# Graph attention layer then graph aggregation layer, each with residual normalisation

A Trainium2 kernel in raw Bass, and a series of changes to it. Each change is traced through the code, then its result is given.

The sync engine loads x, the tensor engine transposes it and multiplies it by `wq` into the `acc` banks, and the vector engine copies the results into `wh` and the score columns. Eight products of `wh` with the exponential columns are split into fp16 high and low parts in `factors`. The tensor engine packs adjacency tiles into bit words, the vector engine unpacks them into masks combined with scores from the scalar engine, and matmuls of masks and factors accumulate in `acc`. The gpsimd, scalar and vector engines finish softmax, ELU, residual and normalisation for each group of 256 rows, and a second layer then reuses the stored words. Every cross-engine order, and many orders inside one engine, rest on explicit semaphore waits.

## The inputs

The reference program's inputs, by name, type and shape:

~~~text
x: float32 [8192, 128]
adj: int32 [8192, 8192]
L0_gnn_W: float32 [128, 128]
L0_gnn_a: float32 [256, 1]
L1_gnn_weight: float32 [256, 128]
L1_gnn_bias: float32 [128]
~~~

## The kernel

This version passes the check below. Parts that the changes do not touch are left out, as marked.

~~~python
from contextlib import ExitStack
import concourse.bass as bass
from concourse import mybir
ALU = mybir.AluOpType
ACT = mybir.ActivationFunctionType
AX = mybir.AxisListType
F32 = mybir.dt.float32
BF16 = mybir.dt.bfloat16
F16 = mybir.dt.float16
F8 = mybir.dt.float8e4
U16 = mybir.dt.uint16
I32 = mybir.dt.int32
P = 128
BITS = 16
WPT = P // BITS
TPG = 2
GROUP = TPG * P
WPG = TPG * WPT
UNIT = 16
HALF = 8
MASK_SLOTS = 8
EDGE_SLOTS = 4
EDGES = 0x4040
BIG = 2.0 ** 88
X_SCALE = 2.0 ** 11
E_SCALE = 2.0 ** 14
F8_ONE = 2.0 ** -9
WIDEST = 10.0
MASKED = 9e15
ADJ_SLOTS = 2
RING_1 = 4
EPS = 1e-5
ALPHA = 0.2
def adj_resnorm_kernel(nc, x, adj, w0, a0, w1, b1, consts, out):
    N, F = x.shape
    NG = N // GROUP
    NJ = N // P
    UPG = NJ // UNIT
    FD = F + 1
    ROW = 2 * FD
    XB = 4
    NX = NJ // XB
    COLS = UNIT * P
    WPU = UNIT * WPG
    s_dram = nc.dram_tensor("s_and_t", [2 * NJ, P], F32, kind="Internal").ap()
    wh_dram = nc.dram_tensor("wh_rows", [N, F], F32, kind="Internal").ap()
    x1_dram = nc.dram_tensor("x1_rows", [N, F], F32, kind="Internal").ap()
    parts_dram = nc.dram_tensor("x1_parts", [N, ROW], F16, kind="Internal").ap()
    ctx = ExitStack()
    with ctx:
        def sb(name, shape, dt):
            return ctx.enter_context(nc.sbuf_tensor(name, shape, dt))
        def sem(name):
            return ctx.enter_context(nc.semaphore(name))
# ... lines 55 to 89 left out
        exp_in = part_sums[:, :, 0:F]
        wh = words[:, NG // 2:, :].rearrange("p g w -> p (g w)").bitcast(F32)[:, 0:NJ * F]\
            .rearrange("p (j f) -> p j f", f=F)
        early = words[:, 2:NG // 2, :].rearrange("p g w -> p (g w)").bitcast(F32)
        sizes, at, early_of = dict(product=3 * UNIT * F, wq=F + 2, w_turn=P, a_sb=2,
                                   s_turn=P, sum_xb=P), 0, {}
        for name, size in sizes.items():
            early_of[name] = early[:, at:at + size]
            at += size
        early_products = early_of["product"].rearrange("p (k j f) -> p k j f", k=3, f=F)
        late_product = edge_ring[:, 2:4, :, :].rearrange("p s j r -> p (s j r)").bitcast(F32)\
            .rearrange("p (j f) -> p j f", f=F)
        product = [early_products[:, k, :, :] if k < 3 else late_product for k in (0, 1, 2, 3, 0, 1, 2, 0)]
        x_in = factors[:, 1, :, :].rearrange("p j r -> p (j r)").bitcast(F32)[:, 0:NJ * F]\
            .rearrange("p (k j f) -> p k j f", k=NX, f=F)
        x_t = early_products[:, 2, 0:2 * XB, :].rearrange("p (k j) f -> p k (j f)", k=2)
        wq, w_turn, a_sb, s_turn, sum_xb = (early_of[n] for n in ("wq", "w_turn", "a_sb", "s_turn", "sum_xb"))
        ring_1 = adj_ring[:, :, :, :].rearrange("p s t c -> p (s t c)").bitcast(U16)[:, 0:RING_1 * UNIT * P]\
            .rearrange("p (s j r) -> p s j r", s=RING_1, j=UNIT)
        ring_1_bytes = ring_1.bitcast(F8)
        turned = level_ring[:, 0, :, :].rearrange("p j r -> p (j r)").bitcast(F32)[:, 0:2 * TPG * P]
        acc = [ctx.enter_context(nc.psum_tensor(f"acc{k}", [P, 512], F32)) for k in range(2 * TPG)]
        pack_ps = [ctx.enter_context(nc.psum_tensor(f"pack_ps{k}", [P, 512], F32)) for k in range(2)]
        turn_ps = [ctx.enter_context(nc.psum_tensor(f"turn_ps{k}", [P, 512], F32)) for k in range(2)]
        consts_in, w0_in, a0_in, w1_in, bias_in = (sem(n) for n in "consts_in w0_in a0_in w1_in bias_in".split())
        x_in_sem = [sem(f"x_in{k}") for k in range(NX // 2)]
        adj_in = [sem("adj_in0"), sem("adj_in1")]
        s_row_in = [sem("s_row_in0"), sem("s_row_in1")]
        rows_in, rows1_in = sem("rows_in"), sem("rows1_in")
        parts_in = [sem(f"parts_in{k}") for k in range(NJ // HALF)]
        s_out, x1_out, parts_out, y_out = (sem(n) for n in "s_out x1_out parts_out y_out".split())
        pack_w_ok, ones_ok, half_ok, tail_ok = (sem(n) for n in "pack_w_ok ones_ok half_ok tail_ok".split())
        w0_turned, w_turn_ok, wa_made, wa_ok = (sem(n) for n in "w0_turned w_turn_ok wa_made wa_ok".split())
        x_turned, x_t_ok, wh_made, wh_ok, top_ok = (sem(n) for n in "x_turned x_t_ok wh_made wh_ok top_ok".split())
        s_turned, s_turn_ok, sum_x_ok, sum_xb_ok = (sem(n) for n in "s_turned s_turn_ok sum_x_ok sum_xb_ok".split())
        mean_made, mean_ok, one_row_ok = (sem(n) for n in "mean_made mean_ok one_row_ok".split())
        t_top_ok, t_max_ok, wh_one_ok, wh_max_ok = (sem(n) for n in "t_top_ok t_max_ok wh_one_ok wh_max_ok".split())
        neg_ok, y_ok_col, uy_ok, exp_cols_ok, t_big_ok = (sem(n) for n in "neg_ok y_col_ok uy_ok exp_cols_ok t_big_ok".split())
        guard_ok, inv_ok, scale_ok, den_ok, den_hi_ok = (sem(n) for n in "guard_ok inv_ok scale_ok den_ok den_hi_ok".split())
        ef_ok, product_ok, product_dve_ok, high_ok, e_low_ok, f_low_ok = (
            sem(n) for n in "ef_ok product_ok product_dve_ok high_ok e_low_ok f_low_ok".split())
        packed, words_ok, unpacked = (sem(n) for n in "packed words_ok unpacked".split())
        score_ok, mask_ok, mask_used, acc_done, neg_ready = (sem(n) for n in "score_ok mask_ok mask_used acc_done neg_ready".split())
        slot_free, masks_there, sums_read = (sem(n) for n in "slot_free masks_there sums_read".split())
        pos_copied, neg_added, nd_ok, flag_ok, full_ok, inv_den_ok, hidden_ok, exp_in_ok, exp_ok, elu_ok = (
            sem(n) for n in "pos_copied neg_added nd_ok flag_ok full_ok inv_den_ok hidden_ok exp_in_ok exp_ok elu_ok".split())
        y_ok, stats_ok, mv_ok, var_ok, rstd_ok, minus_ok, shift_ok, x1_ok, high_part, low_part = (
            sem(n) for n in "y_ok stats_ok mv_ok var_ok rstd_ok minus_ok shift_ok x1_ok high_part low_part".split())
        fill_ok, relu_ok, scaled_ok = sem("fill_ok"), sem("relu_ok"), sem("scaled_ok")
        (low_ok, spread_ok, wide_ok, wh_saved, wh_out, w_t_in, w_wh_in, w_adj_in, w_x_in, w_stored, w_parts_in, w_step,
# ... lines 140 to 168 left out
        HC = N // 2
# ... lines 170 to 173 left out
        def is_wide(eng):
            eng.wait_ge(wide_ok, 1)
            return eng.value_load(wide_flag[0:1, 0:1], min_val=0, max_val=1)
        block = ctx.enter_context(nc.Block())
        @block.sync
        def _(sp):
            def load_adj(g, c):
                sp.wait_ge(packed, UPG * g + c + 1)
                sp.dma_start(adj_ring[:, c % ADJ_SLOTS, :, :], adj_tiles[g, :, :, c * COLS:(c + 1) * COLS])\
                    .then_inc(adj_in[c % ADJ_SLOTS], 16)
            def load_s(g, slot):
                sp.dma_start(s_row[:, slot, :], s_rows[g, :].partition_broadcast(P)).then_inc(s_row_in[slot], 16)
            def store_x1(g):
                sp.wait_ge(x1_ok, TPG * (g + 1))
                sp.dma_start(x1_rows[g], rows_y[:, :, :]).then_inc(x1_out, 16)
                sp.wait_ge(low_part, g + 1)
                sp.dma_start(parts_rows[g], parts[:, :, :]).then_inc(parts_out, 16)
            def load_x(g, first=False):
                if not first:
                    sp.wait_ge(y_ok, g)
                sp.dma_start(rows_x[:, :, :], x_rows[g]).then_inc(rows_in, 16)
# ... lines 195 to 198 left out
            for k in range(NX // 2):
                sp.dma_start(x_in[:, 2 * k:2 * k + 2].rearrange("p k j f -> p (k j) f"),
                             x_tiles[:, 2 * XB * k:2 * XB * (k + 1), :]).then_inc(x_in_sem[k], 16)
            load_adj(0, 0)
            load_adj(0, 1)
# ... lines 204 to 218 left out
            def group(g, slot, first=False, adj_next=True, s_next=True):
                if adj_next:
                    for c in range(UPG):
                        load_adj(g + 1, c)
                if not first:
                    store_x1(g - 1)
                    load_x(g)
                if s_next:
                    sp.wait_ge(score_ok, 8 * (g + 1))
                    load_s(g + 2, slot)
# ... lines 229 to 234 left out
            GPH = HALF // TPG
# ... lines 236 to 246 left out
            def wide_loads(i):
                sp.wait_ge(w_max, i + 1)
                sp.dma_start(adj_all, adj_rows[i]).then_inc(w_adj_in, 16)
                sp.wait_ge(w_y, i + 1)
                sp.dma_start(rows_x[:, 0, :], x_tile[i]).then_inc(w_x_in, 16)
            with sp.If(wide > 0):
                for k in range(NJ // HALF):
                    sp.wait_ge(parts_in[k], 16)
                sp.wait_ge(mask1_ok, UPG)
                sp.sem_inc(w_max, 1)
                sp.sem_inc(w_y, 1)
# ... lines 258 to 266 left out
                sp.wait_ge(w_stored, 32 * (NJ + 1))
                sp.dma_start(factors[:, 0, :, :], parts_tiles).then_inc(w_parts_in, 16)
            def rows_1(g):
                sp.dma_start(rows_x[:, :, :], x1_rows[g]).then_inc(rows1_in, 16)
            def store_1(g):
                sp.wait_ge(out_ok, TPG * (g + 1))
                sp.dma_start(out_rows[g], rows_y[:, :, :]).then_inc(y_out, 16)
# ... lines 274 to 280 left out
            sp.wait_ge(y_out, 16 * NG)
        @block.gpsimd
        def _(pool):
            pool.memset(minus_half, -0.5).then_inc(half_ok, 1)
            pool.wait_ge(t_top_ok, 1)
            pool.wait_ge(low_ok, 2)
            pool.partition_all_reduce(top_low[:, 2:4], top_low[:, 0:2], P, bass.bass_isa.ReduceOp.max).then_inc(t_max_ok, 1)
            pool.wait_ge(wh_one_ok, 1)
            pool.partition_all_reduce(wh_max, wh_one, P, bass.bass_isa.ReduceOp.max).then_inc(wh_max_ok, 1)
            def make_product(n, slot_free=None):
                c, k = n // 2, n % 2
                js = slice(c * UNIT, (c + 1) * UNIT)
                if slot_free is not None:
                    pool.wait_ge(slot_free, 1)
                pool.tensor_tensor(product[n], wh[:, js, :],
                                   (e_col, f_col)[k][:, js].unsqueeze(2).to_broadcast([P, UNIT, F]), ALU.mult)\
                    .then_inc(product_ok, 1)
            pool.wait_ge(ef_ok, 2)
            make_product(2)
            make_product(3)
            make_product(4, e_low_ok)
            make_product(5, f_low_ok)
            def inverse_deviation(n, mv_sem, var_sem, rstd_sem):
                pool.wait_ge(half_ok, 1)
                pool.wait_ge(mv_sem, n)
                pool.tensor_scalar(var_eps, mv[:, :, 1], EPS, None, ALU.add).then_inc(var_sem, TPG)
                pool.wait_ge(var_sem, n)
                pool.tensor_tensor(rstd, var_eps, minus_half, ALU.pow).then_inc(rstd_sem, TPG)
            def softmax_rows(g):
                pool.wait_ge(half_ok, 1)
                pool.wait_ge(neg_added, TPG * (g + 1))
                pool.tensor_tensor(nd, nd, row_sums[:, :, FD:ROW], ALU.add).then_inc(nd_ok, 1)
                for b in range(TPG):
                    pool.wait_ge(mean_ok, 1)
# ... lines 315 to 317 left out
                pool.wait_ge(fill_ok, TPG * (g + 1))
                pool.tensor_tensor(nd, nd, part_sums[:, :, 0:FD], ALU.add).then_inc(full_ok, 1)
                for b in range(TPG):
                    pool.wait_ge(half_ok, 1)
# ... lines 322 to 325 left out
                pool.wait_ge(hidden_ok, TPG * (g + 1))
                pool.tensor_scalar(exp_in, hidden, 0.0, None, ALU.min).then_inc(exp_in_ok, 1)
                pool.wait_ge(half_ok, 1)
                pool.wait_ge(exp_in_ok, g + 1)
                pool.tensor_scalar(hidden, hidden, 0.0, -1.0, ALU.max, ALU.add).then_inc(relu_ok, 1)
            def elu_and_residual(g, first=False):
                pool.wait_ge(relu_ok, g + 1)
                pool.wait_ge(exp_ok, g + 1)
                pool.tensor_tensor(hidden, hidden, exp_in, ALU.add).then_inc(elu_ok, 1)
                pool.wait_ge(elu_ok, g + 1)
                pool.wait_ge(rows_in, 16 * (g + 1))
                if not first:
                    pool.wait_ge(x1_out, 16 * g)
                pool.tensor_tensor(rows_y[:, :, :], hidden, rows_x[:, :, :], ALU.add).then_inc(y_ok, 1)
            def scale_and_shift(g):
                inverse_deviation(TPG * (g + 1), mv_ok, var_ok, rstd_ok)
                pool.tensor_scalar(minus_mean, mv[:, :, 0], -1.0, None, ALU.mult).then_inc(minus_ok, TPG)
                pool.wait_ge(minus_ok, TPG * (g + 1))
                pool.wait_ge(rstd_ok, TPG * (g + 1))
                pool.tensor_tensor(shift, minus_mean, rstd, ALU.mult).then_inc(shift_ok, TPG)
            def low_parts(g):
                pool.wait_ge(half_ok, 1)
                pool.wait_ge(x1_ok, TPG * (g + 1))
                pool.tensor_scalar(scaled, rows_y[:, :, :], X_SCALE, None, ALU.mult).then_inc(scaled_ok, 1)
                pool.wait_ge(scaled_ok, g + 1)
                pool.wait_ge(high_part, g + 1)
                pool.tensor_tensor(parts[:, :, FD:FD + F], scaled, parts[:, :, 0:F], ALU.subtract).then_inc(low_part, 1)
            def output_0(g, first=False):
                softmax_rows(g)
                elu_and_residual(g, first)
                scale_and_shift(g)
                low_parts(g)
# ... lines 358 to 368 left out
        def _(act):
            act.wait_ge(consts_in, 16)
            act.activation(pack_w[:, :], consts_sb[:, P:P + WPT], ACT.Copy).then_inc(pack_w_ok, 1)
            act.wait_ge(w0_turned, 1)
            act.activation(w_turn, turn_ps[0][:, 0:P], ACT.Copy).then_inc(w_turn_ok, 1)
            act.wait_ge(wa_made, 1)
            act.activation(wq[:, F:F + 2], turn_ps[1][:, 0:2], ACT.Copy).then_inc(wa_ok, 1)
            def copy_turned(k):
                act.wait_ge(x_turned, k + 1)
                if k >= 2:
                    act.wait_ge(wh_made, k - 1)
                act.activation(x_t[:, k % 2, :], turn_ps[k % 2][:, :], ACT.Copy, accum_out=x_sums[:, k:k + 1])\
                    .then_inc(x_t_ok, 1)
            def copy_words(g, c):
                act.wait_ge(packed, UPG * g + c + 1 + ADJ_SLOTS)
                act.activation(words[:, g, c * WPU:(c + 1) * WPU], pack_ps[c % 2][:, 0:WPU], ACT.Copy)\
                    .then_inc(words_ok, 1)
            copy_turned(0)
            for k in range(1, NX):
                copy_turned(k)
            act.wait_ge(s_turned, 1)
            act.activation(s_turn, turn_ps[0][:, 0:P], ACT.Copy).then_inc(s_turn_ok, 1)
            copy_words(0, 0)
            copy_words(0, 1)
            act.wait_ge(neg_ok, 2)
            act.activation(e_col, t_col, ACT.Exp, bias=neg_t).then_inc(exp_cols_ok, 1)
            act.activation(f_col, t_col, ACT.Exp, bias=neg_ft, scale=ALPHA).then_inc(exp_cols_ok, 1)
            act.wait_ge(t_big_ok, 1)
            def scores(g, slot, h, first=False):
                if not (first and h < MASK_SLOTS):
                    act.wait_ge(mask_used, 8 * g + h + 1)
                    act.sem_inc(slot_free, 1)
                for j in range(HALF):
                    a = act.activation(level_bytes[:, h % MASK_SLOTS, j, :, :], s_halves[:, slot, :, :], ACT.Relu,
                                       bias=t_big[:, h * HALF + j:h * HALF + j + 1], scale=-BIG,
                                       saturate=False)
                a.then_inc(score_ok, 1)
            def copy_positive(g, first=False):
                if not first:
                    act.wait_ge(elu_ok, g)
                for b in range(TPG):
                    act.wait_ge(acc_done, 3 * g + 2 * b + 1)
                    act.activation(part_sums[:, b, :], acc[2 * b][:, 0:ROW], ACT.Copy,
                                   scale=u_col[:, bass.ds(TPG * g + b, 1)]).then_inc(pos_copied, 1)
            def exponential(g):
                act.wait_ge(exp_in_ok, g + 1)
                act.activation(exp_in, exp_in, ACT.Exp).then_inc(exp_ok, 1)
            def high_parts(g, first=False):
                act.wait_ge(x1_ok, TPG * (g + 1))
                if first:
                    act.wait_ge(tail_ok, 2)
                else:
                    act.wait_ge(parts_out, 16 * g)
                act.activation(parts[:, :, 0:F], rows_y[:, :, :], ACT.Copy, scale=X_SCALE).then_inc(high_part, 1)
            def next_words(g, c, last=False):
                if not (last and c >= 2):
                    copy_words(g + c // 2, (c + 2) % UPG)
            def normalise(g, first=False):
                act.wait_ge(shift_ok, TPG * (g + 1))
                if not first:
                    act.wait_ge(low_part, g)
                for b in range(TPG):
                    act.activation(rows_y[:, b, :], rows_y[:, b, :], ACT.Identity, bias=shift[:, b:b + 1],
                                   scale=rstd[:, b:b + 1]).then_inc(x1_ok, 1)
            def group(g, slot, loads, second=False, last=False):
                act.wait_ge(s_row_in[slot], 16 * loads)
                for h in range(8):
                    scores(g, slot, h)
                    if second and h == UPG + 1:
                        act.wait_ge(wh_saved, 1)
                        act.wait_ge(e_low_ok, UPG)
                        act.wait_ge(f_low_ok, UPG)
                    if h % 2:
                        next_words(g, h // 2, last)
                    if h == 2:
                        copy_positive(g - 1, second)
                    if h == 4:
                        exponential(g - 1)
                    if h == 6:
                        normalise(g - 1, second)
                    if h == 7:
                        high_parts(g - 1, second)
            for c in range(UPG):
                for k in range(2):
                    if c == 0 or c == UPG - 1:
                        act.wait_ge(product_dve_ok, (0 if c == 0 else 2) + k + 1)
                    else:
                        act.wait_ge(product_ok, 2 * (c - 1) + k + 1)
                    act.activation(factors[:, k, c * UNIT:(c + 1) * UNIT, 0:F], product[2 * c + k], ACT.Copy)\
                        .then_inc(high_ok, 1)
                if c == 0:
                    act.wait_ge(s_row_in[0], 16)
                for h in (2 * c, 2 * c + 1):
                    scores(0, 0, h, True)
                if c == 0:
                    act.wait_ge(uy_ok, 2)
                    act.activation(u_col, uy_col, ACT.Exp).then_inc(exp_cols_ok, 1)
                    act.activation(v_col, vy_col, ACT.Exp).then_inc(exp_cols_ok, 1)
# ... lines 467 to 477 left out
            with act.If(is_wide(act) > 0):
                with act.Fori(0, NJ) as i:
# ... lines 480 to 483 left out
                    for q in range(NX):
                        act.wait_ge(w_turned, NX * i + q + 1)
                        act.wait_ge(w_sum, NX * i + q + 1)
                        act.activation(prob_t[q % 2], turn_ps[q % 2][:, :], ACT.Copy).then_inc(w_copied, 1)
                    act.wait_ge(w_elu_in, i + 1)
                    act.activation(mean_row[:, 0:F], mean_row[:, 0:F], ACT.Exp).then_inc(w_elu, 1)
                    act.wait_ge(w_x1, i + 1)
                    act.activation(parts[:, 0, 0:F], rows_y[:, 0, :], ACT.Copy, scale=X_SCALE).then_inc(w_high, 1)
            def copy_sums(g, first=False):
                if first:
                    act.wait_ge(elu_ok, NG)
                else:
                    act.wait_ge(nd1_ok, g)
                act.wait_ge(acc1_done, g + 1)
                act.activation(part_sums[:, 0, :], acc[0][:, 0:ROW], ACT.Copy).then_inc(copied1, 1)
                act.wait_ge(mask1_used, UPG * (g + 1) + RING_1)
                act.activation(part_sums[:, 1, :], acc[1][:, 0:ROW], ACT.Copy).then_inc(copied1, 1)
            def copy_turned_1(g, first=False):
                act.wait_ge(turned1, g + 1)
                if not first:
                    act.wait_ge(proj1_ok, g)
                act.activation(turned, turn_ps[0][:, :], ACT.Copy).then_inc(turned1_ok, 1)
            copy_sums(0, True)
            copy_turned_1(0, True)
# ... lines 508 to 511 left out
        def _(pe):
# ... lines 513 to 522 left out
            def turn_x(k):
                if k % 2 == 0:
                    pe.wait_ge(x_in_sem[k // 2], 16)
                if k >= 2:
                    pe.wait_ge(x_t_ok, k - 1)
                for j in range(XB):
                    m = pe.transpose(turn_ps[k % 2][:, j * P:(j + 1) * P], x_in[:, k, j, :], ident)
                m.then_inc(x_turned, 1)
            def make_wh(k):
                pe.wait_ge(x_t_ok, k + 1)
                if k >= 2:
                    pe.wait_ge(wh_ok, k - 1)
                for j in range(XB):
                    o = (j % 2) * (F + 2)
                    m = pe.matmul(acc[2 * (k % 2) + j // 2][:, o:o + F + 2], x_t[:, k % 2, j * P:(j + 1) * P], wq,
                                  start=True, stop=True)
                m.then_inc(wh_made, 1)
            def packable(g, c, first=False):
                pe.wait_ge(adj_in[c % ADJ_SLOTS], 16 * (UPG // ADJ_SLOTS * g + c // ADJ_SLOTS + 1))
                if not first:
                    pe.wait_ge(words_ok, UPG * g + c - 1)
            def pack(c):
                for j in range(UNIT):
                    for t in range(TPG):
                        low_bytes = adj_ring[:, c % ADJ_SLOTS, t, j * P:(j + 1) * P].bitcast(F8)\
                            .rearrange("p (c b) -> p c b", b=4)[:, :, 0]
                        words_t = pack_ps[c % 2][:, j * WPG:(j + 1) * WPG].rearrange("p (w t) -> p w t", t=TPG)[:, :, t]
                        m = pe.matmul(words_t, low_bytes, pack_w[:, :], start=True, stop=True)
                m.then_inc(packed, 1)
            turn_x(0)
            for k in range(NX):
# ... lines 554 to 556 left out
                if k == NX - 2:
                    pe.wait_ge(pack_w_ok, 1)
                    packable(0, 0, first=True)
                    pack(0)
            pe.wait_ge(wh_ok, NX)
            pe.transpose(turn_ps[0][:, 0:P], cols[:, 0:2, :].rearrange("p k j -> p (k j)"), ident).then_inc(s_turned, 1)
            packable(0, 1, first=True)
# ... lines 564 to 569 left out
            def multiply(g, h, factors_in=False, first=False):
                pe.wait_ge(mask_ok, 8 * g + h + 1)
                pe.sem_inc(masks_there, 1)
                for a in range(2 * TPG):
                    b, neg = a // 2, a % 2
                    if factors_in and a < 2:
                        pe.wait_ge((e_low_ok, f_low_ok)[neg], h // 2 + 1)
                    if h == 0 and not first:
                        pe.wait_ge(neg_added if neg else pos_copied, TPG * (g - 1) + b + 1)
                        pe.sem_inc(sums_read, 1)
                    for j in range(HALF):
# ... lines 581 to 588 left out
            def group(g, first=False, last=False):
                for c in range(UPG):
                    for h in (2 * c, 2 * c + 1):
                        if h % 2 and not last:
                            packable(g + 1, c)
                        multiply(g, h, first and h % 2 == 0, first)
                    if not last:
                        pack(c)
# ... lines 597 to 601 left out
            with pe.If(is_wide(pe) > 0):
# ... lines 603 to 605 left out
                def wide_turn(i, q):
                    pe.wait_ge(w_copied, NX * i + q + 1)
                    for j in range(XB):
                        tile = prob[q // (NX // 2)][:, (XB * (q % (NX // 2)) + j) * P:(XB * (q % (NX // 2)) + j + 1) * P]
                        m = pe.transpose(turn_ps[q % 2][:, j * P:(j + 1) * P], tile, ident)
                    m.then_inc(w_turned, 1)
                pe.sem_inc(w_copied, 2)
                with pe.Fori(0, NJ) as i:
                    pe.wait_ge(w_exp, 2 * i + 2)
                    pe.wait_ge(w_hidden, i + 1)
                    for q in range(NX):
                        wide_turn(i, q)
                        pe.wait_ge(w_copied, NX * i + q + 3)
                        for j in range(XB):
                            m = pe.matmul(acc[0][:, 0:F], prob_t[q % 2][:, j * P:(j + 1) * P], wh_all[:, XB * q + j, :],
                                          start=(q == 0 and j == 0), stop=(q == NX - 1 and j == XB - 1))
                        m.then_inc(w_sum, 1)
                pe.wait_ge(w_parts_in, 16)
                pe.wait_ge(w_masks, UPG)
            def multiply_1(g, c, first=False):
                pe.wait_ge(mask1_ok, UPG * g + c + 1)
                pe.sem_inc(masks_there, 1)
                for b in range(TPG):
                    if c == 0 and first:
                        pe.wait_ge(neg_added if b else pos_copied, TPG * (NG - 1) + 1)
                    elif c == 0:
                        pe.wait_ge(copied1, TPG * (g - 1) + b + 1)
# ... lines 633 to 642 left out
            def turn_rows(g, first=False):
                pe.wait_ge(mean1_ok, TPG * (g + 1))
                pe.wait_ge(rows1_in, 16 * (g + 1))
                if not first:
                    pe.wait_ge(turned1_ok, g)
                for k, rows in enumerate((hidden, rows_x)):
                    for b in range(TPG):
                        m = pe.transpose(turn_ps[0][:, (TPG * k + b) * P:(TPG * k + b + 1) * P], rows[:, b, :], ident)
                m.then_inc(turned1, 1)
# ... lines 652 to 661 left out
            def group_1(g, first=False, second=False):
                for c in range(UPG):
                    multiply_1(g, c, first)
                    if c == 0 and not first:
                        turn_rows(g - 1, second)
                    if c == 1 and not first:
                        project(g - 1, second)
# ... lines 669 to 675 left out
        @block.vector
        def _(dve):
            dve.memset(ones, 1.0).then_inc(ones_ok, 1)
            dve.memset(mean_row[:, F:FD], 1.0).then_inc(one_row_ok, 1)
            dve.memset(parts[:, :, F:FD], 1.0).then_inc(tail_ok, 1)
            dve.memset(parts[:, :, ROW - 1:ROW], 0.0).then_inc(tail_ok, 1)
            def copy_wh(k):
                dve.wait_ge(wh_made, k + 1)
                j0 = XB * k
                for half in range(2):
                    bank = acc[2 * (k % 2) + half][:, 0:2 * (F + 2)].rearrange("p (j f) -> p j f", j=2)
                    dve.tensor_copy(wh[:, j0 + 2 * half:j0 + 2 * half + 2, :], bank[:, :, 0:F])
                    d = dve.tensor_copy(cols[:, 0:2, j0 + 2 * half:j0 + 2 * half + 2],
                                        bank[:, :, F:F + 2].rearrange("p j k -> p k j"))
                d.then_inc(wh_ok, 1)
            def largest_wh(k):
                dve.wait_ge(wh_ok, k + 1)
                dve.tensor_reduce(wh_top[:, k:k + 1], wh[:, XB * k:XB * (k + 1), :], AX.XY,
                                  ALU.max, apply_absolute_value=True).then_inc(top_ok, 1)
            for k in range(NX):
                copy_wh(k)
                if k < NX - 1:
                    largest_wh(k)
            dve.wait_ge(wh_ok, NX)
            dve.tensor_reduce(top_low[:, 0:1], t_col, AX.X, ALU.max).then_inc(t_top_ok, 1)
            dve.tensor_reduce(top_low[:, 1:2], t_col, AX.X, ALU.min).then_inc(low_ok, 1)
            largest_wh(NX - 1)
            dve.wait_ge(low_ok, 1)
            dve.tensor_scalar(top_low[:, 1:2], top_low[:, 1:2], -1.0, None, ALU.mult).then_inc(low_ok, 1)
            dve.wait_ge(top_ok, NX)
            dve.tensor_reduce(wh_one, wh_top[:, :], AX.X, ALU.max).then_inc(wh_one_ok, 1)
            dve.tensor_scalar(t_big, t_col, -BIG, None, ALU.mult).then_inc(t_big_ok, 1)
            dve.wait_ge(x_t_ok, NX)
            dve.tensor_reduce(sum_x, x_sums[:, :], AX.X, ALU.add).then_inc(sum_x_ok, 1)
            dve.wait_ge(sum_x_ok, 1)
            dve.tensor_scalar(sum_xb, ident, 0.0, sum_x, ALU.mult, ALU.add).then_inc(sum_xb_ok, 1)
            dve.wait_ge(t_max_ok, 1)
            dve.tensor_scalar(neg_t, t_max, -1.0, None, ALU.mult).then_inc(neg_ok, 1)
            dve.tensor_scalar(neg_ft, t_max, -ALPHA, None, ALU.mult).then_inc(neg_ok, 1)
            dve.tensor_scalar(t_spread, t_max, top_low[:, 3:4], None, ALU.add).then_inc(spread_ok, 1)
            dve.wait_ge(spread_ok, 1)
            dve.tensor_scalar(wide_flag[:, :], t_spread, WIDEST, None, ALU.is_gt).then_inc(wide_ok, 1)
            dve.wait_ge(wh_max_ok, 1)
            dve.tensor_scalar(wh_one, wh_max, 1e-30, None, ALU.max).then_inc(guard_ok, 1)
            dve.wait_ge(guard_ok, 1)
            dve.reciprocal(inv_wh, wh_one).then_inc(inv_ok, 1)
            dve.wait_ge(inv_ok, 1)
            dve.tensor_scalar(scale_e, inv_wh, E_SCALE, None, ALU.mult).then_inc(scale_ok, 1)
            dve.wait_ge(exp_cols_ok, 2)
            dve.wait_ge(scale_ok, 1)
            for col, den in ((e_col, e_den), (f_col, f_den)):
                dve.tensor_scalar(den, col, E_SCALE, None, ALU.mult).then_inc(den_ok, 1)
                dve.tensor_scalar(col, col, scale_e, None, ALU.mult).then_inc(ef_ok, 1)
            def make_product(n):
                c, k = n // 2, n % 2
                js = slice(c * UNIT, (c + 1) * UNIT)
                dve.wait_ge(ef_ok, k + 1)
                dve.tensor_tensor(product[n], wh[:, js, :],
                                  (e_col, f_col)[k][:, js].unsqueeze(2).to_broadcast([P, UNIT, F]), ALU.mult)\
                    .then_inc(product_dve_ok, 1)
            make_product(0)
            make_product(1)
            dve.tensor_scalar(y_col, s_col, t_max, None, ALU.add).then_inc(y_ok_col, 1)
            dve.wait_ge(den_ok, 2)
            for k, den in enumerate((e_den, f_den)):
                dve.tensor_copy(factors[:, k, :, F], den).then_inc(den_hi_ok, 1)
            dve.wait_ge(y_ok_col, 1)
            dve.tensor_scalar(uy_col, y_col, 1.0 - ALPHA, 0.0, ALU.mult, ALU.min).then_inc(uy_ok, 1)
            dve.tensor_scalar(vy_col, y_col, ALPHA - 1.0, 0.0, ALU.mult, ALU.min).then_inc(uy_ok, 1)
# ... lines 745 to 748 left out
            def unpack(g, c, ring, slot, bits=range(BITS // 2)):
# ... lines 750 to 757 left out
                return d
            def masks(g, c, output=None, second=False):
                dve.wait_ge(mask_used, 8 * g + 2 * c + 2)
                dve.wait_ge(words_ok, UPG * g + c + 1)
                if output == "sums":
                    add_negative(g - 1, second)
                unpack(g, c, edge_ring, c % EDGE_SLOTS, range(0, 6))
                if output == "sums":
                    find_empty(g - 1)
                unpack(g, c, edge_ring, c % EDGE_SLOTS, range(6, 8)).then_inc(unpacked, 1)
                negative(g, c, 0)
                if output == "sums":
                    invert_sum(g - 1)
                elif output == "statistics":
                    statistics(g - 1, stats_ok)
                negative(g, c, 1)
                positive(g, c, 0)
                if output == "statistics":
                    aggregate(g - 1, stats_ok, mv_ok)
                positive(g, c, 1)
            def negative(g, c, k):
                dve.wait_ge(unpacked, UPG * g + c + 1)
                dve.wait_ge(score_ok, 8 * g + 2 * c + k + 1)
                level = level_ring[:, (2 * c + k) % MASK_SLOTS, :, :]
                dve.tensor_tensor(level, level, edge_ring[:, c % EDGE_SLOTS, k * HALF:(k + 1) * HALF, :],
                                  ALU.bitwise_and).then_inc(neg_ready, 1)
            def positive(g, c, k):
                dve.wait_ge(neg_ready, 8 * g + 2 * c + k + 1)
                edges = edge_ring[:, c % EDGE_SLOTS, k * HALF:(k + 1) * HALF, :]
                dve.tensor_tensor(edges, edges, level_ring[:, (2 * c + k) % MASK_SLOTS, :, :], ALU.bitwise_xor)\
                    .then_inc(mask_ok, 1)
            def low_of(n, done):
                c, k = n // 2, n % 2
                js = slice(c * UNIT, (c + 1) * UNIT)
                dve.wait_ge(high_ok, n + 1)
                dve.tensor_tensor(factors[:, k, js, FD:FD + F], product[n], factors[:, k, js, 0:F], ALU.subtract)\
                    .then_inc(done, 1)
            def add_negative(g, first=False):
                if not first:
                    dve.wait_ge(low_part, g)
                for b in range(TPG):
                    dve.wait_ge(pos_copied, TPG * g + b + 1)
                    if b == 0:
                        dve.wait_ge(acc_done, 3 * g + 2)
                    else:
                        dve.wait_ge(mask_used, 8 * (g + 1) + MASK_SLOTS)
                    dve.scalar_tensor_tensor(out=row_sums[:, b, :], in0=acc[2 * b + 1][:, 0:ROW],
                                             scalar=v_col[:, bass.ds(TPG * g + b, 1)], in1=part_sums[:, b, :],
                                             op0=ALU.mult, op1=ALU.add).then_inc(neg_added, 1)
            def find_empty(g):
                dve.wait_ge(nd_ok, g + 1)
                dve.tensor_scalar(flag, row_sums[:, :, F], 0.0, None, ALU.is_equal).then_inc(flag_ok, 1)
            def invert_sum(g):
                dve.wait_ge(full_ok, g + 1)
                dve.reciprocal(inv_den, row_sums[:, :, F]).then_inc(inv_den_ok, 1)
            def statistics(g, stats_sem, rows_ok=None):
                dve.wait_ge(y_ok if rows_ok is None else rows_ok, g + 1)
                for b in range(TPG):
                    d = dve.bn_stats(stats[:, b, :], rows_y[:, b, :])
                d.then_inc(stats_sem, 1)
            def aggregate(g, stats_sem, mv_sem):
                dve.wait_ge(ones_ok, 1)
                dve.wait_ge(stats_sem, g + 1)
                for b in range(TPG):
                    dve.bn_aggr(mv[:, b, :], stats[:, b, :]).then_inc(mv_sem, 1)
            def normalise(g, rstd_sem, done):
                dve.wait_ge(rstd_sem, TPG * (g + 1))
                for b in range(TPG):
                    dve.tensor_scalar(rows_y[:, b, :], rows_y[:, b, :], mv[:, b, 0:1], rstd[:, b:b + 1],
                                      ALU.subtract, ALU.mult).then_inc(done, 1)
            def group(g, second=False):
                masks(g, 0)
                masks(g, 1, "sums", second)
                masks(g, 2, "statistics")
                masks(g, 3)
            for c in range(UPG):
                low_of(2 * c, e_low_ok)
                low_of(2 * c + 1, f_low_ok)
                if c == 2:
                    dve.wait_ge(e_low_ok, 3)
                    make_product(6)
                    make_product(7)
                masks(0, c)
            dve.wait_ge(mean_made, 1)
            dve.tensor_scalar(mean_row[:, 0:F], turn_ps[1][:, 0:F], 1.0 / N, inv_wh, ALU.mult, ALU.mult)\
                .then_inc(mean_ok, 1)
            dve.wait_ge(exp_cols_ok, 4)
            dve.wait_ge(mean_ok, 1)
            dve.wait_ge(one_row_ok, 1)
            group(1, second=True)
            with dve.Fori(2, NG - 1) as g:
                group(g)
            group(NG - 1)
            def masks_1(g, c):
                dve.wait_ge(mask1_used, UPG * g + c + 1)
                unpack(g, c, ring_1, c).then_inc(mask1_ok, 1)
            def means_1(g, first=False):
                dve.wait_ge(copied1, TPG * (g + 1))
                if not first:
                    dve.wait_ge(turned1, g)
                dve.tensor_tensor(nd, part_sums[:, :, 0:FD], part_sums[:, :, FD:ROW], ALU.add).then_inc(nd1_ok, 1)
                dve.wait_ge(nd1_ok, g + 1)
                dve.reciprocal(inv_den, row_sums[:, :, F]).then_inc(inv1_ok, 1)
# ... lines 861 to 864 left out
            def add_bias(g, first=False):
                dve.wait_ge(rows1_in, 16 * (g + 1))
                if not first:
                    dve.wait_ge(y_out, 16 * g)
                dve.tensor_tensor(rows_y[:, :, :], rows_x[:, :, :], bias_row[:, :].unsqueeze(1).to_broadcast([P, TPG, F]),
                                  ALU.add).then_inc(xb1_ok, 1)
            def output_1(g):
                dve.wait_ge(xb1_ok, g + 1)
                dve.wait_ge(proj1_ok, g + 1)
                dve.tensor_tensor(rows_y[:, :, :], turn_ps[1][:, 0:TPG * F].rearrange("p (b f) -> p b f", b=TPG),
                                  rows_y[:, :, :], ALU.add).then_inc(y1_ok, 1)
                statistics(g, stats1_ok, y1_ok)
                aggregate(g, stats1_ok, mv1_ok)
                normalise(g, rstd1_ok, out_ok)
            def finish_layer_0():
                add_negative(NG - 1)
                dve.wait_ge(neg_added, TPG * NG)
                dve.tensor_tensor(nd, nd, row_sums[:, :, FD:ROW], ALU.add).then_inc(nd_ok, 1)
                find_empty(NG - 1)
                dve.wait_ge(flag_ok, NG)
# ... lines 885 to 893 left out
                dve.wait_ge(hidden_ok, TPG * NG)
                dve.tensor_scalar(exp_in, hidden, 0.0, None, ALU.min).then_inc(exp_in_ok, 1)
                dve.wait_ge(exp_ok, NG)
                dve.scalar_tensor_tensor(out=hidden, in0=hidden, scalar=0.0, in1=exp_in, op0=ALU.max, op1=ALU.add)\
# ... lines 898 to 906 left out
                dve.scalar_tensor_tensor(out=parts[:, :, FD:FD + F], in0=rows_y[:, :, :], scalar=X_SCALE,
                                         in1=parts[:, :, 0:F], op0=ALU.mult, op1=ALU.subtract).then_inc(low_part, 1)
            for c in range(UPG):
                masks_1(0, c)
            finish_layer_0()
            def wide_tile(i):
                steps = [0]
                STEPS = 18
                def then(instruction):
                    steps[0] += 1
                    instruction.then_inc(w_step, 1)
                    dve.wait_ge(w_step, STEPS * i + steps[0])
# ... lines 919 to 967 left out
            def group_1(g, first=False):
                for c in range(UPG):
                    if c == UPG // 2:
                        means_1(g - 1, first)
                        add_bias(g - 1, first)
                    masks_1(g, c)
                output_1(g - 1)
# ... lines 975 to 980 left out
def kernel(x, adj, L0_gnn_W, L0_gnn_a, L1_gnn_weight, L1_gnn_bias):
# ... lines 982 to 991 left out
    for name, a in (("x", x), ("adj", adj), ("w0", L0_gnn_W), ("a0", L0_gnn_a), ("w1", L1_gnn_weight),
# ... lines 993 to 995 left out
        args.append(nc.dram_tensor(f"in_{name}", a.shape, _mybir.dt.from_np(a.dtype), kind="ExternalInput").ap())
    args.append(nc.dram_tensor("out_0", x.shape, _mybir.dt.float32, kind="ExternalOutput").ap())
# ... lines 998 to 1001 left out
~~~

## The check

Each version is built for the chip and then run in the instruction-level simulator with its race detector on. The run must end, and the outputs must be finite and agree with the reference within bounds. A version can fail by a data race (a PSUM bank conflict among them), a semaphore race, a deadlock, NaN or inf, wrong values, a read of memory that it has not written, or a refusal by the build. The simulator fills memory that was never written with NaN and refuses most reads of bytes that still belong to an earlier tile.

## Change 1, to the kernel above

This one passes the check and is taken as given; a later change starts from it.

~~~diff
--- before.py
+++ after.py
@@ -120,7 +120,7 @@
         s_out, x1_out, parts_out, y_out = (sem(n) for n in "s_out x1_out parts_out y_out".split())
         pack_w_ok, ones_ok, half_ok, tail_ok = (sem(n) for n in "pack_w_ok ones_ok half_ok tail_ok".split())
         w0_turned, w_turn_ok, wa_made, wa_ok = (sem(n) for n in "w0_turned w_turn_ok wa_made wa_ok".split())
-        x_turned, x_t_ok, wh_made, wh_ok, top_ok = (sem(n) for n in "x_turned x_t_ok wh_made wh_ok top_ok".split())
+        x_turned, x_t_ok, wh_made, wh_ok, wh_half_ok, top_ok = (sem(n) for n in "x_turned x_t_ok wh_made wh_ok wh_half_ok top_ok".split())
         s_turned, s_turn_ok, sum_x_ok, sum_xb_ok = (sem(n) for n in "s_turned s_turn_ok sum_x_ok sum_xb_ok".split())
         mean_made, mean_ok, one_row_ok = (sem(n) for n in "mean_made mean_ok one_row_ok".split())
         t_top_ok, t_max_ok, wh_one_ok, wh_max_ok = (sem(n) for n in "t_top_ok t_max_ok wh_one_ok wh_max_ok".split())
~~~

## Change 2, on top of change 1

~~~diff
--- before.py
+++ after.py
@@ -379,6 +379,10 @@
                     act.wait_ge(wh_made, k - 1)
                 act.activation(x_t[:, k % 2, :], turn_ps[k % 2][:, :], ACT.Copy, accum_out=x_sums[:, k:k + 1])\
                     .then_inc(x_t_ok, 1)
+            def copy_wh_half(k):
+                act.wait_ge(wh_made, k + 1)
+                bank = acc[2 * (k % 2) + 1][:, 0:2 * (F + 2)].rearrange("p (j f) -> p j f", j=2)
+                act.activation(wh[:, XB * k + 2:XB * k + 4, :], bank[:, :, 0:F], ACT.Copy).then_inc(wh_half_ok, 1)
             def copy_words(g, c):
                 act.wait_ge(packed, UPG * g + c + 1 + ADJ_SLOTS)
                 act.activation(words[:, g, c * WPU:(c + 1) * WPU], pack_ps[c % 2][:, 0:WPU], ACT.Copy)\
@@ -386,6 +390,8 @@
             copy_turned(0)
             for k in range(1, NX):
                 copy_turned(k)
+                copy_wh_half(k - 1)
+            copy_wh_half(NX - 1)
             act.wait_ge(s_turned, 1)
             act.activation(s_turn, turn_ps[0][:, 0:P], ACT.Copy).then_inc(s_turn_ok, 1)
             copy_words(0, 0)
@@ -532,6 +538,7 @@
                 pe.wait_ge(x_t_ok, k + 1)
                 if k >= 2:
                     pe.wait_ge(wh_ok, k - 1)
+                    pe.wait_ge(wh_half_ok, k - 1)
                 for j in range(XB):
                     o = (j % 2) * (F + 2)
                     m = pe.matmul(acc[2 * (k % 2) + j // 2][:, o:o + F + 2], x_t[:, k % 2, j * P:(j + 1) * P], wq,
@@ -682,20 +689,21 @@
             def copy_wh(k):
                 dve.wait_ge(wh_made, k + 1)
                 j0 = XB * k
+                banks = [acc[2 * (k % 2) + half][:, 0:2 * (F + 2)].rearrange("p (j f) -> p j f", j=2) for half in range(2)]
+                dve.tensor_copy(wh[:, j0:j0 + 2, :], banks[0][:, :, 0:F])
                 for half in range(2):
-                    bank = acc[2 * (k % 2) + half][:, 0:2 * (F + 2)].rearrange("p (j f) -> p j f", j=2)
-                    dve.tensor_copy(wh[:, j0 + 2 * half:j0 + 2 * half + 2, :], bank[:, :, 0:F])
                     d = dve.tensor_copy(cols[:, 0:2, j0 + 2 * half:j0 + 2 * half + 2],
-                                        bank[:, :, F:F + 2].rearrange("p j k -> p k j"))
+                                        banks[half][:, :, F:F + 2].rearrange("p j k -> p k j"))
                 d.then_inc(wh_ok, 1)
             def largest_wh(k):
                 dve.wait_ge(wh_ok, k + 1)
+                dve.wait_ge(wh_half_ok, k + 1)
                 dve.tensor_reduce(wh_top[:, k:k + 1], wh[:, XB * k:XB * (k + 1), :], AX.XY,
                                   ALU.max, apply_absolute_value=True).then_inc(top_ok, 1)
-            for k in range(NX):
+            copy_wh(0)
+            for k in range(1, NX):
                 copy_wh(k)
-                if k < NX - 1:
-                    largest_wh(k)
+                largest_wh(k - 1)
             dve.wait_ge(wh_ok, NX)
             dve.tensor_reduce(top_low[:, 0:1], t_col, AX.X, ALU.max).then_inc(t_top_ok, 1)
             dve.tensor_reduce(top_low[:, 1:2], t_col, AX.X, ALU.min).then_inc(low_ok, 1)
~~~

The change moves the copy of the odd acc bank into wh from the vector engine to a new scalar-engine function, copy_wh_half, signalled by wh_half_ok, and runs largest_wh one step later. Two things are to be checked: whether every reader of wh is ordered behind the copy_wh_half writes it needs, and whether each odd acc bank is rewritten only after copy_wh_half and the cols copy have read it.

Two engines write disjoint rows of `wh`: for each k the vector engine fills rows 4k and 4k+1, and `copy_wh_half(k)` fills 4k+2 and 4k+3. `largest_wh(k)` waits for `wh_ok` and `wh_half_ok` at k + 1, and `largest_wh(NX - 1)` precedes every `ef_ok` increment on the vector queue. Both printed `make_product` functions run behind `ef_ok`, so these readers are ordered.

`make_wh(k)` rewrites the odd bank last used at k - 2. Its waits for `wh_ok` and `wh_half_ok` at k - 1 cover the cols copy and `copy_wh_half` of k - 2, so the rewrite is ordered.

The two readers of that bank remain. At k = 0 the second cols copy reads `banks[1]` and `copy_wh_half(0)` reads columns 0:F of each block. Both are `acc[1]`, 512 fp32 or one 2 KiB bank, over all partitions, and the one wait in each of `copy_wh(0)` and `copy_wh_half(0)` is for `wh_made` to reach 1. No earlier printed wait on either queue names the other engine's read. The Trainium skill's PSUM page counts two engines reading one bank and quadrant together as a collision even at disjoint columns, with wrong data returned.

Verdict: it fails with a data race.

Result: the version failed with a data race.

~~~text
PsumBankConflict: PSUM bank conflict (core 0): Activation READ(acc1) and the earlier DVE READ(acc1) both use PSUM bank 1, partitions 0-31, and nothing orders them: the earlier instruction is DVE instruction #7 and engine Activation is only synchronized with DVE instructions through #1. Two engines may not access one 2048-byte PSUM bank within the same 32-partition quadrant at the same time, reads included and whether or not their bytes overlap (here partitions 0-127 on DVE and 0-127 on Activation): the bank is one single-ported RAM per partition and the hardware does not arbitrate. On trn2 the NEFF runs to completion and NRT reports TRAINIUM_NC_ERROR_TYPE_PSUM_COLLISION (NRT_EXEC_COMPLETED_WITH_ERR, code 1004), a colliding read can return corrupted data and a colliding Activation or DVE write is mostly dropped; measured for every pairing of a PE write, an Activation read or write and a DVE read or write in one block, clean across quadrants and across banks. Order the two with a semaphore wait, or put them on different banks. (neuron-cc's scheduler fences such pairs, in a pass concourse does not run; Tile serializes the accesses to each PSUM bank.)
[cut]
~~~

## Change 3, to the kernel above

~~~diff
--- before.py
+++ after.py
@@ -96,13 +96,10 @@
         for name, size in sizes.items():
             early_of[name] = early[:, at:at + size]
             at += size
-        early_products = early_of["product"].rearrange("p (k j f) -> p k j f", k=3, f=F)
-        late_product = edge_ring[:, 2:4, :, :].rearrange("p s j r -> p (s j r)").bitcast(F32)\
-            .rearrange("p (j f) -> p j f", f=F)
-        product = [early_products[:, k, :, :] if k < 3 else late_product for k in (0, 1, 2, 3, 0, 1, 2, 0)]
+        product = early_of["product"].rearrange("p (k j f) -> p k j f", k=3, f=F)
         x_in = factors[:, 1, :, :].rearrange("p j r -> p (j r)").bitcast(F32)[:, 0:NJ * F]\
             .rearrange("p (k j f) -> p k j f", k=NX, f=F)
-        x_t = early_products[:, 2, 0:2 * XB, :].rearrange("p (k j) f -> p k (j f)", k=2)
+        x_t = product[:, 2, 0:2 * XB, :].rearrange("p (k j) f -> p k (j f)", k=2)
         wq, w_turn, a_sb, s_turn, sum_xb = (early_of[n] for n in ("wq", "w_turn", "a_sb", "s_turn", "sum_xb"))
         ring_1 = adj_ring[:, :, :, :].rearrange("p s t c -> p (s t c)").bitcast(U16)[:, 0:RING_1 * UNIT * P]\
             .rearrange("p (s j r) -> p s j r", s=RING_1, j=UNIT)
@@ -126,8 +123,8 @@
         t_top_ok, t_max_ok, wh_one_ok, wh_max_ok = (sem(n) for n in "t_top_ok t_max_ok wh_one_ok wh_max_ok".split())
         neg_ok, y_ok_col, uy_ok, exp_cols_ok, t_big_ok = (sem(n) for n in "neg_ok y_col_ok uy_ok exp_cols_ok t_big_ok".split())
         guard_ok, inv_ok, scale_ok, den_ok, den_hi_ok = (sem(n) for n in "guard_ok inv_ok scale_ok den_ok den_hi_ok".split())
-        ef_ok, product_ok, product_dve_ok, high_ok, e_low_ok, f_low_ok = (
-            sem(n) for n in "ef_ok product_ok product_dve_ok high_ok e_low_ok f_low_ok".split())
+        ef_ok, product_ok, high_ok, e_low_ok, f_low_ok = (
+            sem(n) for n in "ef_ok product_ok high_ok e_low_ok f_low_ok".split())
         packed, words_ok, unpacked = (sem(n) for n in "packed words_ok unpacked".split())
         score_ok, mask_ok, mask_used, acc_done, neg_ready = (sem(n) for n in "score_ok mask_ok mask_used acc_done neg_ready".split())
         slot_free, masks_there, sums_read = (sem(n) for n in "slot_free masks_there sums_read".split())
@@ -287,19 +284,6 @@
             pool.partition_all_reduce(top_low[:, 2:4], top_low[:, 0:2], P, bass.bass_isa.ReduceOp.max).then_inc(t_max_ok, 1)
             pool.wait_ge(wh_one_ok, 1)
             pool.partition_all_reduce(wh_max, wh_one, P, bass.bass_isa.ReduceOp.max).then_inc(wh_max_ok, 1)
-            def make_product(n, slot_free=None):
-                c, k = n // 2, n % 2
-                js = slice(c * UNIT, (c + 1) * UNIT)
-                if slot_free is not None:
-                    pool.wait_ge(slot_free, 1)
-                pool.tensor_tensor(product[n], wh[:, js, :],
-                                   (e_col, f_col)[k][:, js].unsqueeze(2).to_broadcast([P, UNIT, F]), ALU.mult)\
-                    .then_inc(product_ok, 1)
-            pool.wait_ge(ef_ok, 2)
-            make_product(2)
-            make_product(3)
-            make_product(4, e_low_ok)
-            make_product(5, f_low_ok)
             def inverse_deviation(n, mv_sem, var_sem, rstd_sem):
                 pool.wait_ge(half_ok, 1)
                 pool.wait_ge(mv_sem, n)
@@ -450,11 +434,9 @@
                         high_parts(g - 1, second)
             for c in range(UPG):
                 for k in range(2):
-                    if c == 0 or c == UPG - 1:
-                        act.wait_ge(product_dve_ok, (0 if c == 0 else 2) + k + 1)
-                    else:
-                        act.wait_ge(product_ok, 2 * (c - 1) + k + 1)
-                    act.activation(factors[:, k, c * UNIT:(c + 1) * UNIT, 0:F], product[2 * c + k], ACT.Copy)\
+                    act.wait_ge(product_ok, 2 * c + k + 1)
+                    act.activation(factors[:, k, c * UNIT:(c + 1) * UNIT, 0:F], product[:, (2 * c + k) % 3, :, :],
+                                   ACT.Copy)\
                         .then_inc(high_ok, 1)
                 if c == 0:
                     act.wait_ge(s_row_in[0], 16)
@@ -730,9 +712,9 @@
                 c, k = n // 2, n % 2
                 js = slice(c * UNIT, (c + 1) * UNIT)
                 dve.wait_ge(ef_ok, k + 1)
-                dve.tensor_tensor(product[n], wh[:, js, :],
+                dve.tensor_tensor(product[:, n % 3, :, :], wh[:, js, :],
                                   (e_col, f_col)[k][:, js].unsqueeze(2).to_broadcast([P, UNIT, F]), ALU.mult)\
-                    .then_inc(product_dve_ok, 1)
+                    .then_inc(product_ok, 1)
             make_product(0)
             make_product(1)
             dve.tensor_scalar(y_col, s_col, t_max, None, ALU.add).then_inc(y_ok_col, 1)
@@ -790,7 +772,8 @@
                 c, k = n // 2, n % 2
                 js = slice(c * UNIT, (c + 1) * UNIT)
                 dve.wait_ge(high_ok, n + 1)
-                dve.tensor_tensor(factors[:, k, js, FD:FD + F], product[n], factors[:, k, js, 0:F], ALU.subtract)\
+                dve.tensor_tensor(factors[:, k, js, FD:FD + F], product[:, n % 3, :, :], factors[:, k, js, 0:F],
+                                  ALU.subtract)\
                     .then_inc(done, 1)
             def add_negative(g, first=False):
                 if not first:
@@ -833,10 +816,9 @@
             for c in range(UPG):
                 low_of(2 * c, e_low_ok)
                 low_of(2 * c + 1, f_low_ok)
-                if c == 2:
-                    dve.wait_ge(e_low_ok, 3)
-                    make_product(6)
-                    make_product(7)
+                if c < UPG - 1:
+                    make_product(2 * c + 2)
+                    make_product(2 * c + 3)
                 masks(0, c)
             dve.wait_ge(mean_made, 1)
             dve.tensor_scalar(mean_row[:, 0:F], turn_ps[1][:, 0:F], 1.0 / N, inv_wh, ALU.mult, ALU.mult)\
~~~

The change makes all eight products on the vector engine in a three-slot product ring, counted by product_ok alone, and drops the gpsimd products and the slot in edge_ring. Two things are to be checked: whether make_product(n) for n of 3 and more is ordered behind the completed low_of(n - 3) read of slot n % 3, and whether each product_ok wait on the scalar engine covers the product it copies.

On the vector queue the c = 0 pass issues `low_of(0, e_low_ok)`, `low_of(1, f_low_ok)`, `make_product(2)` and `make_product(3)`. `low_of(0)` reads slot 0, and `make_product(3)` writes slot 3 % 3 = 0. The only wait in `make_product(3)` is `dve.wait_ge(ef_ok, k + 1)`, here 2, a count reached before `make_product(1)` ran. `low_of(0)` signals `e_low_ok`, and no vector wait between the two names it. `high_ok` at 2 covers the two scalar copies and, through `product_ok` at 2, vector work up to `make_product(1)`, all of it issued before `low_of(0)`. The write to slot 0 is therefore not ordered behind the completed read.

`product_ok` rises once per product in the order 0 to 7, so `act.wait_ge(product_ok, 2 * c + k + 1)` covers product 2c + k. This place holds.

Program order is no completion fence: the Trainium skill's VectorE page says the drain between ops is not a data-visibility fence. Its measured hazard is a read after a write, removed by one intervening op, while here a write follows a read with two ops between. What is broken is the detector's rule, not an order shown to fail on a chip.

Verdict: it fails with a data race.

Result: the version failed with a data race.

~~~text
RaceCondition: Single-core race (core 0)
WRITE(words) without proper synchronization with prior op READ(words) which is DVE instruction #112, but this WRITE is only synchronized with DVE instructions through #107.
Prior Instruction I-3929 : DVE TensorTensor wait:S[high_ok]>=1 out=[dt.float16@factors_set+129:[[33024, 128], [258, 16], [1, 128]]] in=[dt.float32@words_set+1024:[[16384, 128], [1, 2048]], dt.float16@factors_set:[[33024, 128], [258, 16], [1, 128]]] op=AluOpType.subtract  update:S[e_low_ok]++1
Current Instruction I-3935 : DVE TensorTensor wait:S[ef_ok]>=2 out=[dt.float32@words_set+1024:[[16384, 128], [1, 2048]]] in=[dt.float32@words_set+10240:[[16384, 128], [1, 2048]], dt.float32@cols_set+272:[[768, 128], [1, 16], [0, 128]]] op=AluOpType.mult  update:S[product_ok]++1
~~~

## Change 4, to the kernel above

~~~diff
--- before.py
+++ after.py
@@ -96,13 +96,10 @@
         for name, size in sizes.items():
             early_of[name] = early[:, at:at + size]
             at += size
-        early_products = early_of["product"].rearrange("p (k j f) -> p k j f", k=3, f=F)
-        late_product = edge_ring[:, 2:4, :, :].rearrange("p s j r -> p (s j r)").bitcast(F32)\
-            .rearrange("p (j f) -> p j f", f=F)
-        product = [early_products[:, k, :, :] if k < 3 else late_product for k in (0, 1, 2, 3, 0, 1, 2, 0)]
+        product = early_of["product"].rearrange("p (k j f) -> p k j f", k=3, f=F)
         x_in = factors[:, 1, :, :].rearrange("p j r -> p (j r)").bitcast(F32)[:, 0:NJ * F]\
             .rearrange("p (k j f) -> p k j f", k=NX, f=F)
-        x_t = early_products[:, 2, 0:2 * XB, :].rearrange("p (k j) f -> p k (j f)", k=2)
+        x_t = product[:, 2, 0:2 * XB, :].rearrange("p (k j) f -> p k (j f)", k=2)
         wq, w_turn, a_sb, s_turn, sum_xb = (early_of[n] for n in ("wq", "w_turn", "a_sb", "s_turn", "sum_xb"))
         ring_1 = adj_ring[:, :, :, :].rearrange("p s t c -> p (s t c)").bitcast(U16)[:, 0:RING_1 * UNIT * P]\
             .rearrange("p (s j r) -> p s j r", s=RING_1, j=UNIT)
@@ -126,8 +123,8 @@
         t_top_ok, t_max_ok, wh_one_ok, wh_max_ok = (sem(n) for n in "t_top_ok t_max_ok wh_one_ok wh_max_ok".split())
         neg_ok, y_ok_col, uy_ok, exp_cols_ok, t_big_ok = (sem(n) for n in "neg_ok y_col_ok uy_ok exp_cols_ok t_big_ok".split())
         guard_ok, inv_ok, scale_ok, den_ok, den_hi_ok = (sem(n) for n in "guard_ok inv_ok scale_ok den_ok den_hi_ok".split())
-        ef_ok, product_ok, product_dve_ok, high_ok, e_low_ok, f_low_ok = (
-            sem(n) for n in "ef_ok product_ok product_dve_ok high_ok e_low_ok f_low_ok".split())
+        ef_ok, product_ok, high_ok, e_low_ok, f_low_ok = (
+            sem(n) for n in "ef_ok product_ok high_ok e_low_ok f_low_ok".split())
         packed, words_ok, unpacked = (sem(n) for n in "packed words_ok unpacked".split())
         score_ok, mask_ok, mask_used, acc_done, neg_ready = (sem(n) for n in "score_ok mask_ok mask_used acc_done neg_ready".split())
         slot_free, masks_there, sums_read = (sem(n) for n in "slot_free masks_there sums_read".split())
@@ -287,19 +284,6 @@
             pool.partition_all_reduce(top_low[:, 2:4], top_low[:, 0:2], P, bass.bass_isa.ReduceOp.max).then_inc(t_max_ok, 1)
             pool.wait_ge(wh_one_ok, 1)
             pool.partition_all_reduce(wh_max, wh_one, P, bass.bass_isa.ReduceOp.max).then_inc(wh_max_ok, 1)
-            def make_product(n, slot_free=None):
-                c, k = n // 2, n % 2
-                js = slice(c * UNIT, (c + 1) * UNIT)
-                if slot_free is not None:
-                    pool.wait_ge(slot_free, 1)
-                pool.tensor_tensor(product[n], wh[:, js, :],
-                                   (e_col, f_col)[k][:, js].unsqueeze(2).to_broadcast([P, UNIT, F]), ALU.mult)\
-                    .then_inc(product_ok, 1)
-            pool.wait_ge(ef_ok, 2)
-            make_product(2)
-            make_product(3)
-            make_product(4, e_low_ok)
-            make_product(5, f_low_ok)
             def inverse_deviation(n, mv_sem, var_sem, rstd_sem):
                 pool.wait_ge(half_ok, 1)
                 pool.wait_ge(mv_sem, n)
@@ -450,11 +434,9 @@
                         high_parts(g - 1, second)
             for c in range(UPG):
                 for k in range(2):
-                    if c == 0 or c == UPG - 1:
-                        act.wait_ge(product_dve_ok, (0 if c == 0 else 2) + k + 1)
-                    else:
-                        act.wait_ge(product_ok, 2 * (c - 1) + k + 1)
-                    act.activation(factors[:, k, c * UNIT:(c + 1) * UNIT, 0:F], product[2 * c + k], ACT.Copy)\
+                    act.wait_ge(product_ok, 2 * c + k + 1)
+                    act.activation(factors[:, k, c * UNIT:(c + 1) * UNIT, 0:F], product[:, (2 * c + k) % 3, :, :],
+                                   ACT.Copy)\
                         .then_inc(high_ok, 1)
                 if c == 0:
                     act.wait_ge(s_row_in[0], 16)
@@ -729,10 +711,13 @@
             def make_product(n):
                 c, k = n // 2, n % 2
                 js = slice(c * UNIT, (c + 1) * UNIT)
-                dve.wait_ge(ef_ok, k + 1)
-                dve.tensor_tensor(product[n], wh[:, js, :],
+                if n < 3:
+                    dve.wait_ge(ef_ok, k + 1)
+                else:
+                    dve.wait_ge((e_low_ok, f_low_ok)[(n - 3) % 2], (n - 3) // 2 + 1)
+                dve.tensor_tensor(product[:, n % 3, :, :], wh[:, js, :],
                                   (e_col, f_col)[k][:, js].unsqueeze(2).to_broadcast([P, UNIT, F]), ALU.mult)\
-                    .then_inc(product_dve_ok, 1)
+                    .then_inc(product_ok, 1)
             make_product(0)
             make_product(1)
             dve.tensor_scalar(y_col, s_col, t_max, None, ALU.add).then_inc(y_ok_col, 1)
@@ -790,7 +775,8 @@
                 c, k = n // 2, n % 2
                 js = slice(c * UNIT, (c + 1) * UNIT)
                 dve.wait_ge(high_ok, n + 1)
-                dve.tensor_tensor(factors[:, k, js, FD:FD + F], product[n], factors[:, k, js, 0:F], ALU.subtract)\
+                dve.tensor_tensor(factors[:, k, js, FD:FD + F], product[:, n % 3, :, :], factors[:, k, js, 0:F],
+                                  ALU.subtract)\
                     .then_inc(done, 1)
             def add_negative(g, first=False):
                 if not first:
@@ -833,10 +819,9 @@
             for c in range(UPG):
                 low_of(2 * c, e_low_ok)
                 low_of(2 * c + 1, f_low_ok)
-                if c == 2:
-                    dve.wait_ge(e_low_ok, 3)
-                    make_product(6)
-                    make_product(7)
+                if c < UPG - 1:
+                    make_product(2 * c + 2)
+                    make_product(2 * c + 3)
                 masks(0, c)
             dve.wait_ge(mean_made, 1)
             dve.tensor_scalar(mean_row[:, 0:F], turn_ps[1][:, 0:F], 1.0 / N, inv_wh, ALU.mult, ALU.mult)\
~~~

The change makes all eight products on the vector engine in a three-slot ring under product_ok, with make_product waiting on e_low_ok or f_low_ok from n = 3 on. Two things are to be checked: whether that wait's semaphore and count name the completed low_of(n - 3) read of slot n % 3, and whether the waits on product_ok, high_ok and score_ok can all be met in the engines' program order.

`low_of(2 * c, e_low_ok)` and `low_of(2 * c + 1, f_low_ok)` each add 1 per pass, so `e_low_ok` at c + 1 means `low_of(2c)` is complete and `f_low_ok` at c + 1 means `low_of(2c + 1)` is. For n = 2c + 3, n - 3 = 2c selects `e_low_ok` at c + 1. For n = 2c + 2 with c at least 1, n - 3 = 2c - 1 selects `f_low_ok` at c, raised in the previous pass. The wait names the last reader of slot n % 3. That reader had itself waited for `high_ok` at n - 2, so the scalar copy out of the slot is also done. From n = 3 on the wait for `ef_ok` is gone, but `make_product(1)` has already waited for it at 2 on the same queue. Product 2 reuses the bytes of `x_t`, whose last reader, `make_wh(NX - 1)`, was complete when `copy_wh(NX - 1)` passed its wait for `wh_made`.

On the scalar queue, pass c needs `product_ok` at 2c + 2, then raises `high_ok` to 2c + 2 and `score_ok` to 2c + 2. The vector engine makes products 0 and 1 before its loop, and products 2c + 2 and 2c + 3 before `masks(0, c)` waits for `score_ok`. The products that its `high_ok` waits need are already issued, and the new waits need only earlier vector work. These waits form no circle.

Verdict: it passes the check.

Result: the version passed the check.
